# A change to a kernel

A Trainium2 kernel in raw Bass. Each change is traced through the code before it is run; then its result is given, and at the end why.

## The inputs

From the reference program:

~~~python
kernel_name = 'mk_decoder_preln_d2_seqx_r8_778fd9'
~~~

The reference program's inputs, by name, type and shape:

~~~text
x: float32 [128, 64, 128]
ctx_1024: float32 [128, 64, 128]
mask_Bx1xS2_bk0: bool [128, 1, 64]
L0_attn_wq: float32 [128, 128]
L0_attn_bq: float32 [128]
L0_attn_wk: float32 [64, 128]
L0_attn_bk: float32 [64]
L0_attn_wv: float32 [64, 128]
L0_attn_bv: float32 [64]
L0_attn_wo: float32 [128, 128]
L0_attn_bo: float32 [128]
L0_attn_ln_g: float32 [128]
L0_attn_ln_b: float32 [128]
L0_xattn_Wq: float32 [128, 128]
L0_xattn_bq: float32 [128]
L0_xattn_Wk: float32 [128, 128]
L0_xattn_bk: float32 [128]
L0_xattn_Wv: float32 [128, 128]
L0_xattn_bv: float32 [128]
L0_xattn_We: float32 [128, 256]
L0_xattn_be: float32 [128]
L0_ffn_gamma: float32 [128]
L0_ffn_beta: float32 [128]
L0_ffn_w_q: float32 [2048, 128]
L0_ffn_keys: float32 [8, 32, 2, 128]
L0_ffn_key_in: float32 [1024, 128]
L0_ffn_key_out: float32 [1024, 128]
L1_attn_q_w: float32 [128, 128]
L1_attn_q_b: float32 [128]
L1_attn_k_w: float32 [128, 128]
L1_attn_k_b: float32 [128]
L1_attn_v_w: float32 [128, 128]
L1_attn_v_b: float32 [128]
L1_attn_o_w: float32 [128, 128]
L1_attn_o_b: float32 [128]
L1_xattn_W_out: float32 [128, 128]
L1_xattn_scale: float32 []
L1_xattn_log_C: float32 []
L1_ffn_router_w: float32 [128, 8]
L1_ffn_up_w: float32 [8, 128, 512]
L1_ffn_down_w: float32 [8, 512, 128]
~~~

## The kernel

This version passes the check below. Parts that the changes do not touch are left out, as marked.

~~~python
from contextlib import ExitStack
import numpy as np
import concourse.bass as bass
from concourse import mybir
P = 128
SEQ = 64
HEADS = 16
DH = P // HEADS
PAIRS = HEADS // 2
SETS = 2
PER_SET = HEADS // SETS
PARTS = 3
# ... lines 13 to 50 left out
    def before(self, n, base=0):
# ... lines 52 to 58 left out
def need(eng, sem, value):
    if isinstance(value, int) and value <= 0:
        return
    eng.wait_ge(sem, value)
# ... lines 63 to 79 left out
def build(nc, x, ctxT, ctx, mask, consts, rows, cols, wq0, wk0, wv0, wo0, xWq, xWk, xWvT, xWeT, wqk, keysT, key_inT,
          key_out, wq1, wk1, wv1, wo1, wout, scal, router, up, down, out):
    NT = x.shape[0] // P
    NG = NT // GROUP
    with ExitStack() as es:
        def sb(name, shape, dt=F32):
            return es.enter_context(nc.sbuf_tensor(name, shape, dt))
        def sem(name):
            return es.enter_context(nc.semaphore(name))
# ... lines 89 to 106 left out
        rs = sb("rstd", [P, NT])
        t64 = sb("t64", [P, 8, NT])
        sc = sb("scalars", [P, 32])
# ... lines 110 to 238 left out
        psG = ps[:, 4:6, :].rearrange("p b (c d) -> p (b c) d", d=P)
        psH = ps[:, 6:8, :].rearrange("p b (c d) -> p (b c) d", d=P)
        psM = bank(6, 0)
        psSim = ps[:, 7, :]
        psU = [ps[:, 2 * n:2 * n + 2, :].rearrange("p b (c d) -> p (b c) d", d=DUO * P) for n in range(RING)]
        psD, psGB = [bank(4 + n, 0, DUO * P) for n in range(2)], bank(6, 0, DUO * P)
        GB = Mk[:, :].rearrange("p (u n) -> p u n", u=2)
        gates_of = t64[:, 0:8, :].rearrange("p n t -> p (n t)")[:, 0:2 * DUO * 2 * MOE].rearrange("p (u t n) -> p u t n", u=2, t=DUO)
        psGT = ps[0:2 * MOE, 7, DUO * P:2 * DUO * P]
        psB = bank(7, 0, DUO * P).rearrange("p (t d) -> p t d", t=DUO)
        cTv = cT[:, :].rearrange("p (t b q) -> p t b q", b=2, q=SEQ)
        cTt = cT[:, :].rearrange("p (t d) -> p t d", d=P)
        xTt = xT_all.rearrange("p (t d) -> p t d", d=P)
        cT_duo = cT[:, :].rearrange("p (t d) -> p t d", d=DUO * P)
        xs_duo = xs[:, :, :].rearrange("p (s t) d -> p s t d", t=DUO)
        xs_g, o_g, xT_g, cT_g = by_group(xs), by_group(o_all), by_group(xTt), by_group(cTt)
        rs_g, mean_g = group_cols(rs[:, :]), group_cols(mv[:, 0, :])
        loaded, ctx_loaded, tables, experts_in, stored = sem("loaded"), sem("ctxT_loaded"), sem("tables_loaded"), sem("experts_loaded"), sem("stored")
        X_PARTS = 4
        x_in = [sem(f"x_part{n}_in") for n in range(X_PARTS)]
        ctx_in = [sem("ctx_tile0_in"), sem("ctx_tile1_in")]
# ... lines 260 to 266 stand in the diff
        s_done, mx_ready, less_max, probs_ready = sem("scores_done"), sem("max_ready"), sem("less_max"), sem("probs_ready")
        turned, turned_ready = sem("probsT_done"), sem("probsT_ready")
        sT_done, tanh_done, pv_done = sem("scoresT_done"), sem("tanh_done"), sem("pv_done")
        rec_ready, o_ready, oT_done, oT_ready = sem("rec_ready"), sem("o_ready"), sem("oT_done"), sem("oT_ready")
        y_done, y_used = sem("y_done"), sem("y_used")
        x_added, x_seen = sem("x_added"), sem("x_seen")
        ln_step, ln_gain, ln_ready, squares_done = sem("ln_step"), sem("ln_gain"), sem("ln_ready"), sem("squares_done")
        o_seen, xT_seen, sim_seen, ln_seen, y_seen, pe_seen = sem("o_seen"), sem("xT_seen"), sem("sim_seen"), sem("ln_seen"), sem("y_seen"), sem("pe_seen")
        e_done, vT_done, e_ready, vT_ready, v_raw, v_ready = (
            sem("e_done"), sem("vT_done"), sem("e_ready"), sem("vT_ready"), sem("v_raw"), sem("v_ready"))
        xs_done, xmx_ready, nmx_ready, p_ready, pT_raw, pT_ready, xo_done, rden_ready, xrec_ready = (
            sem("xscores_done"), sem("xmax_ready"), sem("xnegmax_ready"), sem("xprobs_ready"), sem("xprobsT_raw"),
            sem("xprobsT_ready"), sem("xout_done"), sem("rden_ready"), sem("xrec_ready"))
        bn_done = sem("bn_done")
        xb_ready, sim_done, v8_ready, d_ready, ex_ready = (
            sem("xb_ready"), sem("sim_done"), sem("v8_ready"), sem("d_ready"), sem("ex_ready"))
        t8_ready, z_ready, rz_ready = sem("t8_ready"), sem("z_ready"), sem("rz_ready")
        ee_ready, ep_ready, ww_ready, g_part = sem("ee_ready"), sem("ep_ready"), sem("ww_ready"), sem("g_part")
        cd_ready, cd_seen = sem("cd_ready"), sem("cd_seen")
        h_done, h_ready, hg_ready, m_done = sem("h_done"), sem("h_ready"), sem("hg_ready"), sem("m_done")
        y_used_x, y_used_m = sem("xout_used"), sem("memory_used")
        lg_done, lg_ready, lg_less_max, le_ready = sem("lg_done"), sem("lg_ready"), sem("lg_less_max"), sem("le_ready")
        a_step, a_split, w_step, w_split = sem("a_step"), sem("a_split"), sem("w_step"), sem("w_split")
        d_step, d_split, pick_ready, g_turned, gT_ready, g_ready = sem("d_step"), sem("d_split"), sem("pick_ready"), sem("gates_turned_done"), sem("gates_turned_ready"), sem("gates_taken")
        up_done, hid_ready, h_up_ready, h_split, down_done = (
            sem("up_done"), sem("hidden_ready"), sem("hidden_up_ready"), sem("hidden_split"), sem("down_done"))
        gb_done, gb_ready = sem("gates_spread_done"), sem("gates_spread_ready")
        prod_ready, acc_done, back_done, out_ready = sem("prod_ready"), sem("acc_done"), sem("back_done"), sem("out_ready")
# ... lines 295 to 304 left out
        def _(sp):
            loads = [
# ... lines 307 to 311 left out
                (mask4[:, :], mask), (sc[:, 0:2], scal),
# ... lines 313 to 319 left out
            for dst, src in loads:
                sp.dma_start(dst, src).then_inc(loaded, 16)
# ... lines 322 to 335 left out
            ov = out.rearrange("(t p) d -> p t d", p=P)
            parts = 4
            for n in range(parts):
                a, b = n * NT // parts, (n + 1) * NT // parts
                sp.wait_ge(out_ready, b // DUO)
                sp.dma_start(ov[:, a:b, :], xs[:, a:b, :]).then_inc(stored, 16)
            sp.wait_ge(stored, 16 * parts)
        @block.gpsimd
        def _(pool):
            pool.memset(ones[:, :], 1.0).then_inc(ones_ready, 1)
            own_head = C("own_head").unsqueeze(1).unsqueeze(3).to_broadcast([P, SETS, PER_SET, SEQ])
            def spread(base):
                def seg(T):
                    u = T.u
                    if base == ATTN["cross1"]:
                        pool.wait_ge(aT_ready, T.now(NORM["cross1"]))
                        need(pool, sT_done, T.before(2))
                    else:
                        pool.wait_ge(kc_ready, T.now(base))
                        need(pool, s_done, T.step(SETS, -SETS, base))
                    pool.tensor_tensor(KX[:, u].rearrange("p g (h k) -> p g h k", h=PER_SET),
# ... lines 357 to 364 stand in the diff
                pool.wait_ge(ln_step, T.now())
                pool.sem_inc(ln_seen, 1)
                pool.tensor_tensor(o, o, R("g0").unsqueeze(1).to_broadcast([P, GROUP, P]), ALU.mult).then_inc(ln_gain, 1)
                pool.wait_ge(ln_gain, T.now())
# ... lines 369 to 379 stand in the diff
                best = EX[:, T.u, NS:].rearrange("p (n k) -> p n k", k=TOPK)
                need(pool, t8_ready, T.before(1))
                pool.tensor_tensor(CD.rearrange("p h (i j) -> p h i j", i=TOPK),
                                   best[:, 0:PH].unsqueeze(3).to_broadcast([P, PH, TOPK, TOPK]),
                                   best[:, PH:].unsqueeze(2).to_broadcast([P, PH, TOPK, TOPK]), ALU.mult).then_inc(cd_ready, 1)
            def outer(first, last):
                def seg(T):
                    pool.wait_ge(ex_ready, T.now())
                    for h in range(first, last):
                        a, b = NKEY * h, NKEY * (PH + h)
                        need(pool, ww_ready, T.step(PH, h + 1 - HRING))
                        pool.tensor_tensor(EE[:, h % HRING, :].rearrange("p (i j) -> p i j", i=NKEY),
                                           EX[:, T.u, a:a + NKEY].unsqueeze(2).to_broadcast([P, NKEY, NKEY]),
                                           EX[:, T.u, b:b + NKEY].unsqueeze(1).to_broadcast([P, NKEY, NKEY]),
# ... lines 394 to 403 stand in the diff
            pool.wait_ge(d_step, 1)
            pool.tensor_tensor(d_low[:, :, :, :], down_w, d_up[:, :, :, :].bitcast(F32), ALU.subtract).then_inc(d_split, 1)
        @block.scalar
        def _(act):
            act.wait_ge(loaded, 16 * N_LOADS)
            act.activation(sc[:, 2:3], sc[:, 1:2], ACT.Exp).then_inc(bound_ready, 1)
            act.wait_ge(folds_done, 1)
# ... lines 411 to 419 stand in the diff
                    need(act, projected, T.before(2, projected_base))
                    act.activation(aT[:, T.u, :], psA, ACT.Copy).then_inc(aT_ready, 1)
                return seg
            def exps(base):
                def seg(T):
                    act.wait_ge(less_max, T.step(SETS, SETS, base))
                    act.activation(PQ[:, T.u, :], PQ[:, T.u, :], ACT.Exp).then_inc(probs_ready, 1)
                return seg
            def copy_probsT(base, half):
                def seg(T):
                    act.wait_ge(turned, T.step(2, half + 1, base))
                    if half == 0:
                        need(act, pv_done, T.before(2, base))
                    act.activation(PT[:, T.u, half * 512:half * 512 + 512], psPT[:, half, :], ACT.Copy).then_inc(turned_ready, 1)
                return seg
            def copy_k(base):
                def seg(T):
                    act.wait_ge(k_done, T.now(base))
                    need(act, kx_ready, T.before(2, base))
                    for g in range(SETS):
                        ins = act.activation(KC[:, T.u, g, :], psKc[:, g, :], ACT.Identity, bias=bk_s[:, g:g + 1])
                    ins.then_inc(kc_ready, 1)
                return seg
            def copy_q(base):
                def seg(T):
                    act.wait_ge(q_done, T.now(base))
                    need(act, s_done, T.step(SETS, -SETS, base))
                    for g in range(SETS):
                        for b in range(2):
                            part = slice(SEQ * b, SEQ * b + SEQ)
                            ins = act.activation(QB[part, T.u, g, part], psQ[part, g, :], ACT.Identity, bias=bq_s[part, g:g + 1])
                    ins.then_inc(qb_ready, 1)
                return seg
            def copy_oT(base):
                def seg(T):
                    act.wait_ge(oT_done, T.now(base))
# ... lines 456 to 468 stand in the diff
                for t in range(GROUP):
# ... lines 470 to 482 stand in the diff
                need(act, e_done, T.before(2))
                act.activation(aTg[:, T.u], psAx, ACT.Copy).then_inc(aT_ready, 1)
            def entangle(T):
                u = T.u
                act.wait_ge(e_done, T.now())
                need(act, xs_done, T.before(2))
                act.activation(ent[:, u], psE, ACT.Tanh, bias=sc[:, 12:13]).then_inc(e_ready, 1)
                act.wait_ge(vT_done, T.now())
                need(act, v_raw, T.before(2))
                act.activation(VT[:, u], psVT, ACT.Identity, bias=K("xbv")).then_inc(vT_ready, 1)
            def x_exps(T):
                u = T.u
                act.wait_ge(v_raw, T.now())
                need(act, xo_done, T.before(2))
                act.activation(Vt[:, u], psVx, ACT.Copy).then_inc(v_ready, 1)
                act.wait_ge(nmx_ready, T.now())
                need(act, pT_raw, T.before(2))
                need(act, rden_ready, T.before(2))
                for b in range(2):
                    part = slice(SEQ * b, SEQ * b + SEQ)
                    ins = act.activation(PB[part, u, :, part], SX[part, u], ACT.Exp, scale=XSCALE)
                ins.then_inc(p_ready, 1)
            def copy_pT(T):
                act.wait_ge(pT_raw, T.now())
# ... lines 507 to 518 stand in the diff
                act.activation(xb[:, T.u, :], xTt[:, T.t, :], ACT.Identity, scale=sc[:, 13:14], bias=sc[:, 14:15])\
                    .then_inc(xb_ready, 1)
            def key_exps(T):
                act.wait_ge(d_ready, T.now())
                act.activation(EX[:, T.u, :], EX[:, T.u, :], ACT.Exp).then_inc(ex_ready, 1)
            def shares(first, last):
                def seg(T):
                    act.wait_ge(rz_ready, T.now())
                    for h in range(first, last):
                        act.wait_ge(ee_ready, T.step(PH, h + 1))
                        need(act, ww_ready, T.step(PH, h + 1 - 2))
                        act.activation(psEP[h % 2], EE[:, h % HRING, :], ACT.Copy, scale=RZ[:, T.u, h:h + 1]).then_inc(ep_ready, 1)
                return seg
            def hidden(T):
                act.wait_ge(h_done, T.now())
# ... lines 534 to 545 stand in the diff
                act.wait_ge(sT_done, T.now())
                need(act, pv_done, T.before(2, b2))
                act.activation(PT[:, T.u, :], psST, ACT.Tanh, scale=sc[:, 3:4]).then_inc(tanh_done, 1)
            def bounded_exps(T):
                act.wait_ge(tanh_done, T.now())
                act.activation(PT[:, T.u, :], PT[:, T.u, :], ACT.Exp, scale=sc[:, 2:3], bias=tile_col(mbias[:, :], T))\
                    .then_inc(probs_ready, 1)
            def copy_q_as_is(T):
                act.wait_ge(aT_raw, T.now(NORM["cross1"]))
# ... lines 555 to 561 stand in the diff
            def keep_aT(T):
                act.wait_ge(aT_raw, T.now(NORM["routing"]))
                need(act, lg_done, T.before(2))
                act.activation(cT_g[:, T.t], psAg[T.u], ACT.Copy)
                act.activation(aTg[:, T.u], psAg[T.u], ACT.Copy).then_inc(aT_ready, 1)
            staggered(nc, act, NG, [(1, keep_aT)])
            act.wait_ge(lg_less_max, 1)
            act.activation(le, le, ACT.Exp).then_inc(le_ready, 1)
            act.wait_ge(phase, PHASE["experts"])
            def gelu(T, e):
                n = e % RING
                act.wait_ge(up_done, T.step(MOE, e + 1))
                need(act, h_split, T.step(MOE, e + 1 - RING))
                act.activation(hid[n], psU[n], ACT.Gelu_apprx_tanh).then_inc(hid_ready, 1)
            def upper_half(T, e):
                n = e % RING
                act.wait_ge(hid_ready, T.step(MOE, e + 1))
                need(act, down_done, T.step(MOE, e + 1 - RING))
                act.activation(h_up[:, n], hid[n], ACT.Copy).then_inc(h_up_ready, 1)
            def keep_gates(T, e):
                act.wait_ge(gb_done, T.step(MOE, e + 1))
                need(act, prod_ready, T.step(MOE, e - 1))
# ... lines 584 to 594 left out
        def _(pe):
            pe.wait_ge(loaded, 16 * N_LOADS)
            pe.wait_ge(ones_ready, 1)
            pe.wait_ge(quantised, 1)
            pe.matmul(bank(3, 0, 4), ones[:, :], sc[:, 4:8], start=True, stop=True).then_inc(sums_done, 1)
# ... lines 600 to 721 left out
            def out_project(ready, rbase, base, src, w, shared=None):
                def seg(T):
                    pe.wait_ge(ready, T.now(rbase))
                    need(pe, y_used, T.before(1, base))
                    if shared is not None:
                        sem, n, sbase = shared
                        pe.wait_ge(sem, T.ahead(n, sbase, NT))
                    pe.matmul(psY, src(T.u), w, start=True, stop=True).then_inc(y_done, 1)
# ... lines 730 to 878 left out
            def down_project(T, e):
# ... lines 880 to 883 left out
                pe.matmul(psGB, pick[0:2 * MOE, e:e + 1].to_broadcast([2 * MOE, P]), gT[0:2 * MOE, T.u, :], start=True, stop=True)\
# ... lines 885 to 893 left out
                pe.wait_ge(acc_done, T.step(MOE, MOE))
                pe.wait_ge(gT_ready, T.ahead(2, 0, NT // DUO))
                need(pe, out_ready, T.before(1))
                for t in range(DUO):
                    ins = pe.transpose(psB[:, t, :], acc[:, T.u, t * P:t * P + P], ident)
                ins.then_inc(back_done, 1)
            def ups(e):
                return lambda T: up_project(T, e)
            def downs(e):
                return lambda T: down_project(T, e)
            def between(first, last):
                def seg(T):
                    for e in range(first, last):
                        up_project(T, e)
                        down_project(T, e - RING)
                return seg
            pe.wait_ge(pick_ready, 1)
            pe.wait_ge(w_split, 1)
            pe.wait_ge(d_split, 1)
            staggered(nc, pe, NT // DUO, [(1, ups(0)), (2, downs(MOE - 2)), (1, ups(1)), (2, downs(MOE - 1)), (0, turn_gates),
                                          (1, between(2, 6)), (2, back), (1, between(6, MOE))])
# ... lines 915 to 926 stand in the diff
                dve.tensor_reduce(t64[:, 3, first:last], xs[:, first:last, :], X, ALU.max)
                dve.tensor_reduce(t64[:, 4, first:last], xs[:, first:last, :], X, ALU.min)
                def input_stats(T):
                    dve.bn_stats(st_all[:, T.t + first, :], xs[:, T.t + first, :])
                staggered(nc, dve, last - first, [(0, input_stats)])
            dve.wait_ge(loaded, 16 * N_LOADS)
            quant = ((wq0_s, P * P), (wk0_s, 2 * SEQ * P), (small[:, WV0, :], 2 * SEQ * P),
                     (small[:, WO0, :], P * P))
            for n, (w, count) in enumerate(quant):
                dve.tensor_reduce(sc[:, 4 + n:5 + n], w, X, ALU.add, apply_absolute_value=True)
                dve.drain()
            dve.sem_inc(quantised, 1)
            dve.wait_ge(sums_done, 1)
            for n, (w, count) in enumerate(quant):
                dve.tensor_scalar(sc[:, 16 + n:17 + n], bank(3, n, 1), 1.0 / count, 1e-5, ALU.mult, ALU.max)
            dve.drain()
            dve.reciprocal(sc[:, 20:24], sc[:, 16:20])
            dve.tensor_scalar(sc[:, 24:25], sc[:, 16:17], HSCALE, None, ALU.mult)
            dve.drain()
            for n, (w, count) in enumerate(quant):
                dve.tensor_scalar(w, w, sc[:, 20 + n:21 + n], MAGIC, ALU.mult, ALU.add)
                dve.drain()
                dve.tensor_scalar(w, w, -MAGIC, 1.0, ALU.add, ALU.min)
                dve.drain()
                if n < 3:
                    dve.tensor_scalar(w, w, -1.0, sc[:, 24:25] if n == 0 else sc[:, 16 + n:17 + n], ALU.max, ALU.mult)
# ... lines 953 to 960 left out
            dve.tensor_tensor(sc[:, 12:13], bank(4, 0, 1), K("xbe"), ALU.add)
            dve.tensor_scalar(sc[:, 3:4], sc[:, 0:1], HSCALE, None, ALU.mult)
            dve.tensor_copy(mbias[:, :], mask4[:, :].bitcast(U8))
            dve.wait_ge(bound_ready, 1)
            dve.drain()
            dve.tensor_scalar(mbias[:, :], mbias[:, :], NEG, sc[:, 2:3], ALU.mult, ALU.subtract)
            dve.wait_ge(folds_ready, 1)
            def blank_values(name):
                for u in range(2):
                    dve.tensor_copy(VB[:, u, :], C(name))
                dve.memset(QB[:, :, :, :], 0.0)
            def bias_columns(bq, bk):
                dve.tensor_copy(bq_s[:, :], K(bq))
                dve.tensor_copy(bk_s[:, :], K(bk))
            dve.drain()
            dve.memset(sc[:, 25:26], -MAGIC)
            blank_values("vones_pairs")
            bias_columns("bq0", "bk0")
            def row_moments():
                dve.drain()
                even, odd = st_all[:, :, 1], st_all[:, :, 4]
                dve.tensor_tensor(mv[:, 0, :], even, odd, ALU.add)
                dve.tensor_tensor(t64[:, 0, :], even, odd, ALU.subtract)
                dve.tensor_tensor(mv[:, 1, :], st_all[:, :, 2], st_all[:, :, 5], ALU.add)
                dve.drain()
                dve.tensor_scalar(mv[:, 0, :], mv[:, 0, :], 0.5, None, ALU.mult)
                dve.scalar_tensor_tensor(out=t64[:, 0, :], in0=t64[:, 0, :], scalar=0.25, in1=t64[:, 0, :], op0=ALU.mult, op1=ALU.mult)
                dve.drain()
                dve.scalar_tensor_tensor(out=mv[:, 1, :], in0=mv[:, 1, :], scalar=1.0 / P, in1=t64[:, 0, :], op0=ALU.mult, op1=ALU.add)
# ... lines 990 to 996 stand in the diff
            dve.drain()
# ... lines 998 to 1004 stand in the diff
                dve.tensor_tensor(t64[:, 7, :], largest, factor, ALU.mult)
                dve.drain()
                dve.tensor_scalar(t64[:, 7, :], t64[:, 7, :], 1e-5, 1.0 / 127.0, ALU.max, ALU.mult)
                dve.drain()
                dve.reciprocal(t64[:, 4, :], t64[:, 7, :])
                if back is None:
                    dve.tensor_copy(s_in[:, 1, :], t64[:, 7, :])
                else:
                    dve.tensor_scalar(s_in[:, 1, :], t64[:, 7, :], back, None, ALU.mult)
                dve.drain()
                dve.tensor_tensor(s_in[:, 0, :], t64[:, 4, :], factor, ALU.mult)
                dve.drain()
            quant_factors(t64[:, 3, :], rs[:, :])
            dve.sem_inc(phase, 1)
            def quantised_rows(T):
                u = T.u
                need(dve, aT_raw, T.before(2, NORM["attn0"]))
                dve.tensor_scalar(xn[:, u, :], xs[:, T.t, :], tile_col(mv[:, 0, :], T), tile_col(s_in[:, 0, :], T), ALU.subtract, ALU.mult)\
                    .then_inc(xn_step, 1)
                dve.wait_ge(xn_step, T.step(2, 1))
                dve.tensor_scalar(xn[:, u, :], xn[:, u, :], MAGIC, -MAGIC, ALU.add, ALU.add).then_inc(xn_step, 1)
# ... lines 1026 to 1035 left out
            def normed_rows(base):
                def seg(T):
                    need(dve, aT_raw, T.before(2, base))
                    dve.tensor_scalar(xn[:, T.u, :], xs[:, T.t, :], tile_col(mv[:, 0, :], T), tile_col(rs[:, :], T), ALU.subtract, ALU.mult)\
# ... lines 1040 to 1060 left out
            def less_maxima(base, g):
                def seg(T):
# ... lines 1063 to 1065 left out
                    dve.tensor_tensor(set_of(PQ, T.u, g), psS[:, heads, :],
                                      mx[:, T.u, heads].unsqueeze(2).to_broadcast([P, PER_SET, SEQ]), ALU.subtract).then_inc(less_max, 1)
                return seg
            def normalised(base, obase):
                def seg(T):
                    u = T.u
                    dve.wait_ge(pv_done, T.now(base))
                    dve.reciprocal(rec[:, u, 0:HEADS], psOq[:, :, DH]).then_inc(rec_ready, 1)
# ... lines 1074 to 1077 left out
                    dve.tensor_tensor(to.rearrange("p (h d) -> p h d", h=HEADS), psOq[:, :, 0:DH],
                                      rec[:, u, 0:HEADS].unsqueeze(2).to_broadcast([P, HEADS, DH]), ALU.mult).then_inc(o_ready, 1)
                return seg
            st_g = by_group(st_all[:, :, :])
            def stats_of_new(T):
                dve.drain()
# ... lines 1084 to 1086 left out
                def seg(T):
                    u = T.u
                    dve.wait_ge(y_done, T.now(base))
                    if bias is None:
                        dve.tensor_tensor(xs[:, T.t, :], psY, xs[:, T.t, :], ALU.add).then_inc(y_used, 1)
                        stats_of_new(T)
                        return
                    if scale is None:
                        dve.tensor_tensor(ytmp[:, u, :], psY, bias, ALU.add).then_inc(y_used, 1)
                    else:
                        dve.scalar_tensor_tensor(out=ytmp[:, u, :], in0=psY, scalar=tile_col(scale[:, :], T), in1=bias, op0=ALU.mult,
                                                 op1=ALU.add).then_inc(y_used, 1)
                    dve.wait_ge(y_used, T.now(base))
                    dve.tensor_tensor(xs[:, T.t, :], xs[:, T.t, :], ytmp[:, u, :], ALU.add)
                    stats_of_new(T)
                return seg
            def output_stats(T):
                dve.wait_ge(o_ready, T.now())
                dve.sem_inc(o_seen, 1)
                dve.bn_stats(st_all[:, T.t, :], o_all[:, T.t, :])
            b0 = ATTN["attn0"]
            staggered(nc, dve, NT, [(5, normalised(b0, None)), (3, maxima(b0, 0)), (3, maxima(b0, 1)), (3, less_maxima(b0, 0)), (3, less_maxima(b0, 1)),
# ... lines 1109 to 1115 stand in the diff
                    o = o_g[:, T.t, t, :]
                    ins = dve.tensor_scalar(o, o, mean_g[:, T.t, t:t + 1], rs_g[:, T.t, t:t + 1], ALU.subtract, ALU.mult)
                ins.then_inc(ln_step, 1)
            def output_max(T):
                dve.wait_ge(ln_ready, T.now())
                dve.tensor_reduce(group_cols(t64[:, 3, :])[:, T.t], o_g[:, T.t], X, ALU.max, apply_absolute_value=True)
            staggered(nc, dve, NG, [(0, output_norm), (3, output_max)])
            dve.wait_ge(squares_done, NT)
# ... lines 1124 to 1130 stand in the diff
            def quantised_output(T):
                u = T.u
                need(dve, aT_raw, T.before(2, NORM["out0"]))
                for t in range(GROUP):
                    ins = dve.tensor_scalar(xng[:, u, t, :], o_g[:, T.t, t, :], quant_g[:, T.t, t:t + 1], MAGIC, ALU.mult, ALU.add)
                ins.then_inc(xn_ready, 1)
            def scaled_projection(T):
                dve.wait_ge(y_done, T.now(PROJ["out0"]))
                need(dve, x_added, T.before(2))
                for t in range(GROUP):
                    ins = dve.scalar_tensor_tensor(out=yg[:, T.u, t, :], in0=psYg[T.u][:, t, :], scalar=back_g[:, T.t, t:t + 1],
                                                   in1=R("bo0"), op0=ALU.mult, op1=ALU.add)
                ins.then_inc(y_used, 1)
            def stats_of_added(T):
                dve.wait_ge(x_added, T.now())
                dve.sem_inc(x_seen, 1)
                for t in range(GROUP):
# ... lines 1148 to 1154 stand in the diff
            def x_maxima(T):
                u = T.u
                dve.wait_ge(xs_done, T.now())
                dve.tensor_reduce(xden[:, 0, u, :], psSx, X, ALU.max).then_inc(xmx_ready, 1)
                dve.wait_ge(xmx_ready, T.now())
                need(dve, p_ready, T.before(2))
                dve.tensor_tensor(SX[:, u], psSx, xden[:, 0, u, :].unsqueeze(2).to_broadcast([P, GROUP, SEQ]), ALU.subtract)\
                    .then_inc(nmx_ready, 1)
            def x_sums(T):
                u = T.u
                dve.wait_ge(p_ready, T.now())
                dve.tensor_reduce(xden[:, 1, u, :], PB[:, u], X, ALU.add).then_inc(rden_ready, 1)
                dve.wait_ge(rden_ready, T.now())
                dve.reciprocal(xden[:, 2, u, :], xden[:, 1, u, :]).then_inc(xrec_ready, 1)
            def add_cross(T):
                u = T.u
                dve.wait_ge(xrec_ready, T.now())
                dve.wait_ge(xo_done, T.now())
                for t in range(GROUP):
                    ins = dve.scalar_tensor_tensor(out=xs_g[:, T.t, t, :], in0=psXO[:, t, :], scalar=xden[:, 2, u, t:t + 1],
                                                   in1=xs_g[:, T.t, t, :], op0=ALU.mult, op1=ALU.add)
                ins.then_inc(y_used_x, 1)
                dve.drain()
                for t in range(GROUP):
# ... lines 1179 to 1185 stand in the diff
                dve.sem_inc(xT_seen, 1)
                dve.bn_stats(bnst[:, T.t, :], xT_g[:, T.t].rearrange("p t d -> p (t d)")).then_inc(bn_done, 1)
            staggered(nc, dve, NG, [(0, normed_groups(NORM["bn"])), (2, feature_stats)])
# ... lines 1189 to 1195 stand in the diff
            dve.drain()
            dve.tensor_tensor(sc[:, 14:15], K("beta"), sc[:, 29:30], ALU.subtract)
            dve.wait_ge(aT_ready, NORM["bn"] + NG)
            dve.drain()
            dve.sem_inc(phase, 1)
            sim = psSim.rearrange("p (n k) -> p n k", k=NKEY)
            def top_keys(T):
                dve.wait_ge(sim_done, T.now())
                dve.sem_inc(sim_seen, 1)
                for n in range(2 * PH):
                    ins = dve.max(V8[:, T.u, n, :], sim[:, n, :])
                ins.then_inc(v8_ready, 1)
            def less_best(T):
                u = T.u
                dve.wait_ge(v8_ready, T.now())
                need(dve, ee_ready, T.step(PH, -PH))
                dve.tensor_tensor(EX[:, u, NS:].rearrange("p (n k) -> p n k", k=TOPK), V8[:, u],
                                  V8[:, u, :, 0:1].to_broadcast([P, 2 * PH, TOPK]), ALU.subtract)
                dve.tensor_tensor(EX[:, u, 0:NS].rearrange("p (n k) -> p n k", k=NKEY), sim,
                                  V8[:, u, :, 0:1].to_broadcast([P, 2 * PH, NKEY]), ALU.subtract).then_inc(d_ready, 1)
            def top_pairs(T):
                dve.wait_ge(cd_ready, T.now())
# ... lines 1218 to 1224 left out
            def pair_shares(T):
                dve.wait_ge(z_ready, T.now())
                dve.reciprocal(RZ[:, T.u, :], Z[:, T.u, :]).then_inc(rz_ready, 1)
            def chosen(first, last):
                def seg(T):
                    for h in range(first, last):
                        dve.wait_ge(ep_ready, T.step(PH, h + 1))
                        need(dve, g_part, T.step(PH, h + 1 - HRING))
                        dve.scalar_tensor_tensor(out=WW[:, h % HRING, :], in0=EE[:, h % HRING, :], scalar=T8[:, T.u, h, TOPK - 1:TOPK],
                                                 in1=psEP[h % 2], op0=ALU.is_ge, op1=ALU.mult).then_inc(ww_ready, 1)
                return seg
            def gated(T):
                dve.wait_ge(h_ready, T.now())
                dve.wait_ge(g_part, T.step(PH, PH))
                need(dve, m_done, T.before(1))
                dve.tensor_tensor(HG, psG, HT, ALU.mult).then_inc(hg_ready, 1)
            def add_memory(T):
                dve.wait_ge(m_done, T.now())
                dve.tensor_tensor(xs[:, T.t, :], psM, xs[:, T.t, :], ALU.add).then_inc(y_used_m, 1)
                stats_of_new(T)
            staggered(nc, dve, NT, [(1, chosen(0, 1)), (2, gated), (0, top_keys), (0, less_best), (1, chosen(1, 2)), (2, add_memory),
# ... lines 1246 to 1252 stand in the diff
            dve.sem_inc(phase, 1)
            b1 = ATTN["attn1"]
            staggered(nc, dve, NT, [(5, normalised(b1, OUTT["attn1"])), (6, add_output("attn1", R("bo1"))), (3, maxima(b1, 0)), (3, maxima(b1, 1)),
# ... lines 1256 to 1262 stand in the diff
            b2 = ATTN["cross1"]
            def ctx_values(T):
                u = T.u
                dve.wait_ge(ctx_in[u], T.pair * 16 + 16)
                need(dve, pv_done, T.before(2, b2))
                for b in range(2):
                    part = slice(SEQ * b, SEQ * b + SEQ)
                    ins = dve.tensor_copy(VBh[part, u, :, b, 0:DH], ctile[part, u, :].rearrange("p (h d) -> p h d", h=HEADS))
                ins.then_inc(vb_ready, 1)
            def place_heads(T):
                u = T.u
                dve.wait_ge(k_done, T.now(b2))
                need(dve, sT_done, T.before(2))
                for b in range(2):
                    part = slice(SEQ * b, SEQ * b + SEQ)
                    ins = dve.tensor_copy(QB[part, u, :, part], psKd[part])
                ins.then_inc(qb_ready, 1)
            def normalised_heads(T):
                u = T.u
                dve.wait_ge(pv_done, T.now(b2))
                r = rec[0:SEQ, u, :].rearrange("p (h b) -> p h b", h=HEADS)
                dve.reciprocal(r, psOh[:, :, :, DH]).then_inc(rec_ready, 1)
                dve.wait_ge(rec_ready, T.now(b2))
                need(dve, oT_done, T.before(2, OUTT["cross1"]))
                dve.tensor_tensor(O[0:SEQ, u].rearrange("p b (h d) -> p h b d", h=HEADS), psOh[:, :, :, 0:DH],
                                  r.unsqueeze(3).to_broadcast([SEQ, HEADS, 2, DH]), ALU.mult).then_inc(o_ready, 1)
# ... lines 1289 to 1295 stand in the diff
                dve.tensor_copy(by_group(lg)[:, T.t], psRg[T.u])
                for t in range(GROUP):
                    ins = dve.max(l8_of[:, T.u, t, :], psRg[T.u][:, t, :])
                ins.then_inc(lg_ready, 1)
            def keep_largest(T):
                dve.wait_ge(lg_ready, T.now())
                dve.tensor_copy(by_group(l8)[:, T.t], l8_of[:, T.u])
            staggered(nc, dve, NG, [(5, keep_largest), (4, logits), (0, normed_groups(NORM["routing"]))])
            dve.drain()
            dve.tensor_tensor(le, lg, l8[:, :, 0:1].to_broadcast([P, NT, MOE]), ALU.subtract).then_inc(lg_less_max, 1)
            dve.tensor_tensor(lw, lg, l8[:, :, MOE_K - 1:MOE_K].to_broadcast([P, NT, MOE]), ALU.is_ge)
            dve.wait_ge(le_ready, 1)
            dve.drain()
            dve.tensor_tensor(lw, lw, le, ALU.mult)
            dve.drain()
            dve.tensor_reduce(lz[:, 0, :], lw, X, ALU.add)
            dve.drain()
            dve.reciprocal(lz[:, 1, :], lz[:, 0, :])
            dve.drain()
            dve.tensor_tensor(lw, lw, lz[:, 1, :].unsqueeze(2).to_broadcast([P, NT, MOE]), ALU.mult)
            dve.drain()
            dve.tensor_copy(lw_up[:, :, :], lw)
            dve.tensor_copy(pick[:, :], C("pick"))
            dve.drain()
            dve.tensor_copy(gates_at[:, :, 0:MOE], lw_up[:, :, :].bitcast(F32))
            dve.tensor_tensor(gates_at[:, :, MOE:2 * MOE], lw, lw_up[:, :, :].bitcast(F32), ALU.subtract).then_inc(pick_ready, 1)
            dve.drain()
# ... lines 1323 to 1442 left out
~~~

## The check

Each version is built for the chip and then run in the instruction-level simulator with its race detector on. The run must end, and the outputs must be finite and agree with the reference within bounds. A version can fail by a data race, a semaphore race, a deadlock, NaN or inf, wrong values, a read of memory that it has not written, or a refusal by the build. The simulator fills memory that was never written with NaN and refuses most reads of bytes that still belong to an earlier tile. The race detector takes semaphore waits and drains, with what follows from them, as order. Queue order serves between TensorE's matmuls and transposes, except in the row-tile case below; on another engine it does not order a compute instruction's write after an earlier compute instruction's read, whatever the distance. It also counts as data races, when nothing orders them, two engines on one PSUM bank and 32-partition quadrant, reads included; two matmuls from different row tiles of one tiling mode into one bank and quadrant; and two Pool instructions in which different Q7 cores both read or both write the same 16 partitions, the cores being counted from each operand's start partition. A wait on an engine's compute instruction covers its earlier compute instructions. Most reads of SBUF or PSUM bytes last written under another tensor's name are refused, padding included.

## Change 1, to the kernel above

~~~diff
--- before.py
+++ after.py
@@ -260,7 +260,7 @@
         ones_ready, sums_done, quantised, folds_done, folds_ready, bound_ready = (
             sem("ones_ready"), sem("sums_done"), sem("quantised"), sem("folds_done"), sem("folds_ready"), sem("bound_ready"))
         phase = sem("phase_ready")
-        var_ready, std_ready = sem("var_ready"), sem("std_ready")
+        var_ready, root_ready = sem("var_ready"), sem("root_ready")
         xn_step, xn_ready, aT_raw, aT_ready = sem("xn_step"), sem("xn_ready"), sem("aT_raw"), sem("aT_ready")
         q_done, k_done, v_done = sem("q_done"), sem("k_done"), sem("v_done")
         qb_ready, kc_ready, kx_ready, vb_ready = sem("qb_ready"), sem("kc_ready"), sem("kx_ready"), sem("vb_ready")
@@ -357,8 +357,16 @@
                                        KC[:, u].unsqueeze(2).to_broadcast([P, SETS, PER_SET, SEQ]), own_head, ALU.mult)\
                         .then_inc(kx_ready, 1)
                 return seg
+            pool.memset(sc[:, 31:32], -0.5).then_inc(ones_ready, 1)
+            pool.wait_ge(ones_ready, 2)
+            def roots(n, dst, width=NT):
+                pool.wait_ge(var_ready, n)
+                pool.tensor_tensor(dst, t64[:, 0, 0:width], sc[:, 31:32].to_broadcast([P, width]), ALU.pow).then_inc(root_ready, 1)
+            roots(1, rs[:, :])
+            roots(2, t64[:, 6, :])
             pool.wait_ge(phase, PHASE["attn0"])
             staggered(nc, pool, NT, [(0, spread(ATTN["attn0"]))])
+            roots(3, rs[:, :])
             pool.wait_ge(phase, PHASE["norm0"])
             def gain_and_shift(T):
                 o = o_g[:, T.t]
@@ -369,11 +377,15 @@
                 pool.sem_inc(ln_seen, 1)
                 pool.tensor_tensor(o, o, R("b0").unsqueeze(1).to_broadcast([P, GROUP, P]), ALU.add).then_inc(ln_ready, 1)
             staggered(nc, pool, NG, [(0, gain_and_shift)])
+            roots(4, t64[:, 6, :])
             def add_projection(T):
                 pool.wait_ge(y_used, T.now(PROJ["out0"]))
                 pool.sem_inc(y_seen, 1)
                 pool.tensor_tensor(xs_g[:, T.t], xs_g[:, T.t], yg[:, T.u], ALU.add).then_inc(x_added, 1)
             staggered(nc, pool, NG, [(0, add_projection)])
+            roots(5, rs[:, :])
+            roots(6, rs[:, :])
+            roots(7, sc[:, 28:29], 1)
             pool.wait_ge(phase, PHASE["memory"])
             def best_pairs(T):
                 pool.wait_ge(ex_ready, T.now())
@@ -394,10 +406,13 @@
                                            ALU.mult).then_inc(ee_ready, 1)
                 return seg
             staggered(nc, pool, NT, [(1, outer(0, 6)), (0, best_pairs), (1, outer(6, PH))])
+            roots(8, rs[:, :])
             pool.wait_ge(phase, PHASE["attn1"])
             staggered(nc, pool, NT, [(0, spread(ATTN["attn1"]))])
+            roots(9, rs[:, :])
             pool.wait_ge(phase, PHASE["cross1"])
             staggered(nc, pool, NT, [(0, spread(ATTN["cross1"]))])
+            roots(10, rs[:, :])
             pool.wait_ge(w_step, 1)
             pool.tensor_tensor(w_low[:, :, :], up_w, w_up[:, :, :].bitcast(F32), ALU.subtract).then_inc(w_split, 1)
             pool.tensor_copy(d_up[:, :, :, :], down_w).then_inc(d_step, 1)
@@ -411,9 +426,6 @@
             act.activation(small[:, A1, :], bank(0, 0), ACT.Copy)
             act.activation(small[:, A2, :], bank(0, P), ACT.Copy)
             act.activation(Mk[:, :], ps[:, 1, :], ACT.Copy).then_inc(folds_ready, 1)
-            def deviations(n, width=NT):
-                act.wait_ge(var_ready, n)
-                act.activation(t64[:, 1, 0:width], t64[:, 0, 0:width], ACT.Sqrt).then_inc(std_ready, 1)
             def copy_aT(base, projected, projected_base):
                 def seg(T):
                     act.wait_ge(aT_raw, T.now(base))
@@ -456,13 +468,10 @@
                     need(act, y_done, T.before(2, PROJ["attn1" if base == OUTT["attn1"] else "cross1"]))
                     act.activation(OT[:, T.u, :], psOT, ACT.Copy).then_inc(oT_ready, 1)
                 return seg
-            deviations(1)
-            deviations(2)
             act.wait_ge(phase, PHASE["attn0"])
             b0 = ATTN["attn0"]
             staggered(nc, act, NT, [(1, copy_aT(NORM["attn0"], v_done, b0)), (4, copy_probsT(b0, 0)), (1, copy_k(b0)),
                                     (4, copy_probsT(b0, 1)), (1, copy_q(b0)), (3, exps(b0))])
-            deviations(3)
             def squares(T):
                 act.wait_ge(ln_ready, T.now())
                 need(act, squares_done, T.step(GROUP, -GROUP))
@@ -470,13 +479,11 @@
                     act.activation(aTg[:, T.u, t, :], o_g[:, T.t, t, :], ACT.Square, accum_out=group_cols(t64[:, 2, :])[:, T.t, t:t + 1])\
                         .then_inc(squares_done, 1)
             staggered(nc, act, NG, [(0, squares)])
-            deviations(4)
             def copy_ints(T):
                 act.wait_ge(aT_raw, T.now(NORM["out0"]))
                 need(act, y_done, T.before(2, PROJ["out0"]))
                 act.activation(ints[:, T.u], psAg[T.u], ACT.Identity, bias=sc[:, 25:26]).then_inc(aT_ready, 1)
             staggered(nc, act, NG, [(1, copy_ints)])
-            deviations(5)
             act.wait_ge(phase, PHASE["cross0"])
             def copy_xnT(T):
                 act.wait_ge(aT_raw, T.now(NORM["cross0"]))
@@ -507,12 +514,10 @@
                 need(act, xo_done, T.before(2))
                 act.activation(PBT[:, T.u], psXT, ACT.Copy).then_inc(pT_ready, 1)
             staggered(nc, act, NG, [(1, copy_xnT), (3, copy_pT), (2, x_exps), (1, entangle)])
-            deviations(6)
             def keep_xT(T):
                 act.wait_ge(aT_raw, T.now(NORM["bn"]))
                 act.activation(xT_g[:, T.t], psAg[T.u], ACT.Copy).then_inc(aT_ready, 1)
             staggered(nc, act, NG, [(1, keep_xT)])
-            deviations(7, 1)
             act.wait_ge(phase, PHASE["memory"])
             def normed(T):
                 need(act, sim_done, T.before(2))
@@ -534,12 +539,10 @@
                 need(act, hg_ready, T.before(1))
                 act.activation(HT, psH, ACT.Gelu).then_inc(h_ready, 1)
             staggered(nc, act, NT, [(2, shares(0, 3)), (1, key_exps), (2, shares(3, 7)), (2, hidden), (0, normed), (2, shares(7, PH))])
-            deviations(8)
             act.wait_ge(phase, PHASE["attn1"])
             b1 = ATTN["attn1"]
             staggered(nc, act, NT, [(1, copy_aT(NORM["attn1"], v_done, b1)), (4, copy_probsT(b1, 0)), (5, copy_oT(OUTT["attn1"])),
                                     (1, copy_k(b1)), (4, copy_probsT(b1, 1)), (1, copy_q(b1)), (3, exps(b1))])
-            deviations(9)
             act.wait_ge(phase, PHASE["cross1"])
             b2 = ATTN["cross1"]
             def tanhs(T):
@@ -555,7 +558,6 @@
                 need(act, kx_ready, T.before(2, b2))
                 act.activation(KC[:, T.u], psKc, ACT.Copy).then_inc(aT_ready, 1)
             staggered(nc, act, NT, [(3, tanhs), (5, copy_oT(OUTT["cross1"])), (1, copy_q_as_is), (3, bounded_exps)])
-            deviations(10)
             act.wait_ge(phase, PHASE["routing"])
             act.wait_ge(experts_in, 32)
             act.activation(w_up[:, :, :], up_w, ACT.Copy).then_inc(w_step, 1)
@@ -915,12 +917,10 @@
         @block.vector
         def _(dve):
             seen = [0]
-            def rsqrt(dst, src, width=NT):
+            def rsqrt(src, width=NT):
                 seen[0] += 1
                 dve.tensor_scalar(t64[:, 0, 0:width], src, EPS, None, ALU.add).then_inc(var_ready, 1)
-                dve.wait_ge(std_ready, seen[0])
-                dve.reciprocal(dst, t64[:, 1, 0:width])
-                dve.drain()
+                dve.wait_ge(root_ready, seen[0])
             for n in range(X_PARTS):
                 first, last = n * NT // X_PARTS, (n + 1) * NT // X_PARTS
                 dve.wait_ge(x_in[n], 16)
@@ -990,7 +990,7 @@
                 dve.drain()
             row_moments()
             mean, var = mv[:, 0, :], mv[:, 1, :]
-            rsqrt(rs[:, :], var)
+            rsqrt(var)
             dve.tensor_tensor(t64[:, 5, :], rs[:, :], rs[:, :], ALU.mult)
             dve.tensor_tensor(t64[:, 3, :], t64[:, 3, :], mean, ALU.subtract)
             dve.tensor_tensor(t64[:, 4, :], mean, t64[:, 4, :], ALU.subtract)
@@ -998,7 +998,7 @@
             dve.tensor_tensor(t64[:, 5, :], t64[:, 5, :], var, ALU.mult)
             dve.tensor_tensor(t64[:, 3, :], t64[:, 3, :], t64[:, 4, :], ALU.max)
             dve.drain()
-            rsqrt(t64[:, 6, :], t64[:, 5, :])
+            rsqrt(t64[:, 5, :])
             dve.tensor_tensor(rs[:, :], rs[:, :], t64[:, 6, :], ALU.mult)
             dve.drain()
             def quant_factors(largest, factor, back=None):
@@ -1109,7 +1109,7 @@
                                     (5, output_stats), (3, place_v(b0, R("bv0"))),
                                     (0, quantised_rows)])
             row_moments()
-            rsqrt(rs[:, :], var)
+            rsqrt(var)
             dve.sem_inc(phase, 1)
             def output_norm(T):
                 for t in range(GROUP):
@@ -1124,7 +1124,7 @@
             dve.drain()
             dve.tensor_scalar(t64[:, 5, :], t64[:, 2, :], 1.0 / P, None, ALU.mult)
             dve.drain()
-            rsqrt(t64[:, 6, :], t64[:, 5, :])
+            rsqrt(t64[:, 5, :])
             quant_factors(t64[:, 3, :], t64[:, 6, :], sc[:, 19:20])
             dve.sem_inc(phase, 1)
             quant_g, back_g = group_cols(s_in[:, 0, :]), group_cols(s_in[:, 1, :])
@@ -1148,7 +1148,7 @@
                     dve.bn_stats(st_g[:, T.t, t, :], xs_g[:, T.t, t, :])
             staggered(nc, dve, NG, [(0, quantised_output), (3, scaled_projection), (5, stats_of_added)])
             row_moments()
-            rsqrt(rs[:, :], var)
+            rsqrt(var)
             dve.memset(PB[:, :, :], 0.0)
             dve.drain()
             dve.sem_inc(phase, 1)
@@ -1179,7 +1179,7 @@
                     dve.bn_stats(st_g[:, T.t, t, :], xs_g[:, T.t, t, :])
             staggered(nc, dve, NG, [(2, x_maxima), (3, x_sums), (4, add_cross), (0, normed_groups(NORM["cross0"]))])
             row_moments()
-            rsqrt(rs[:, :], var)
+            rsqrt(var)
             dve.sem_inc(phase, 1)
             def feature_stats(T):
                 dve.wait_ge(aT_ready, T.now(NORM["bn"]))
@@ -1189,7 +1189,7 @@
             dve.wait_ge(bn_done, NG)
             dve.bn_aggr(sc[:, 26:28], bnst[:, :, :].rearrange("p t s -> p (t s)"))
             dve.drain()
-            rsqrt(sc[:, 28:29], sc[:, 27:28], 1)
+            rsqrt(sc[:, 27:28], 1)
             dve.tensor_tensor(sc[:, 13:14], sc[:, 28:29], K("gamma"), ALU.mult)
             dve.drain()
             dve.tensor_tensor(sc[:, 29:30], sc[:, 26:27], sc[:, 13:14], ALU.mult)
@@ -1246,7 +1246,7 @@
                                     (1, chosen(2, 6)), (0, top_pairs), (0, pair_sums), (1, chosen(6, 7)), (0, pair_shares),
                                     (1, chosen(7, PH))])
             row_moments()
-            rsqrt(rs[:, :], var)
+            rsqrt(var)
             blank_values("vones_pairs")
             bias_columns("bq1", "bk1")
             dve.drain()
@@ -1256,7 +1256,7 @@
                                     (3, less_maxima(b1, 0)), (3, less_maxima(b1, 1)),
                                     (3, place_v(b1, R("bv1"))), (0, normed_rows(NORM["attn1"]))])
             row_moments()
-            rsqrt(rs[:, :], var)
+            rsqrt(var)
             blank_values("vones_heads")
             dve.drain()
             dve.sem_inc(phase, 1)
@@ -1289,7 +1289,7 @@
             staggered(nc, dve, NT, [(6, add_output("cross1", None)), (3, ctx_values), (0, normed_rows(NORM["cross1"])),
                                     (2, place_heads), (4, normalised_heads)])
             row_moments()
-            rsqrt(rs[:, :], var)
+            rsqrt(var)
             dve.sem_inc(phase, 1)
             def logits(T):
                 dve.wait_ge(lg_done, T.now())
~~~

### Trace

1. Hunks in diff order.
- Semaphore `std_ready` becomes `root_ready`; the count is unchanged.
- Pool gains `memset(sc[:, 31:32], -0.5)` with an increment of `ones_ready`, a wait for 2, the helper `roots`, and `roots(1, rs)` and `roots(2, t64[:, 6, :])`; `roots(3)` stands after the attn0 spread.
- Pool gains `roots(4, t64[:, 6, :])` after `gain_and_shift`, then `roots(5)`, `roots(6)` and `roots(7, sc[:, 28:29], 1)` after `add_projection`.
- Pool gains `roots(8)` after the memory loop, `roots(9)` after attn1, `roots(10)` after cross1.
- ACT loses `deviations` and its ten calls, with their waits on `var_ready` and writes of `t64[:, 1]`.
- DVE's `rsqrt` loses `dst`, the reciprocal and the drain, and waits on `root_ready`. Its ten calls are shortened.

2. Do the tenfold pairs match in number and destination? DVE calls in program order, with the old destination:
- 1 `rs`; 2 `t64[:, 6, :]`; 3 `rs` (norm0); 4 `t64[:, 6, :]` (after squares); 5 `rs` (before cross0).
- 6 `rs` (before bn); 7 `sc[:, 28:29]`, width 1; 8 `rs` (after memory); 9 `rs` (after attn1); 10 `rs` (after cross1).

The `roots` calls give the same destinations for n = 1 to 10, and `seen[0]` counts 1 to 10. Each call raises `var_ready` once and `root_ready` once.

3. Does Pool's place in its program block anything? Trip 1: DVE raises `var_ready` to 1 and waits `root_ready` >= 1; Pool needs only its own memsets. Call 2 is alike, and only then does DVE raise `phase` for attn0, which Pool waits for next. Middle: after the norm0 phase Pool runs `gain_and_shift` for NG groups and parks in `roots(4)`. DVE reaches call 4 after `ln_ready` and `squares_done` at NT, all of which that finished loop feeds. `roots(5)` follows `add_projection`, and DVE's `stats_of_added` needs `x_added` from that loop. Pool has no cross0 work, so it parks in 6 and 7, and DVE raises `phase` for memory after call 7. Last: `roots(10)` precedes `pool.wait_ge(w_step, 1)`. ACT raises `w_step` only after the routing phase, which DVE raises after call 10. Pool serves `roots(10)` before it asks for `w_step`, so no cycle forms.

4. Is the constant ready and legal? `sc[:, 31:32]` is fp32 SBUF, filled by Pool's memset, and `pool.wait_ge(ones_ready, 2)` stands before its first read. The printed columns of `sc` end at 29, and the scalar DMA writes only `sc[:, 0:2]`. Uses in left-out lines cannot be judged. PE waits `ones_ready` >= 1, which the first memset meets; both increments come from Pool, in queue order, so the wait has one producing stream. Completion of either increment at or past 1 covers the memset of `ones`, as a wait on an engine's compute instruction covers its earlier compute instructions.

5. Is the `pow` operand set allowed? `t64[:, 0, 0:width]` and the broadcast of `[P, 1]` to `[P, width]` are both SBUF, the output is SBUF, all fp32 over 128 partitions. The PSUM prohibition on GpSimd is not touched. The Trainium skill does not say which engines take `pow` as a two-tensor operation; this stays a residual risk, with no line against it.

6. Is the value the same? Before: 1 / sqrt(v + EPS). Now: (v + EPS) ** -0.5. The first square root takes a variance plus EPS, the second rs^2 * var plus EPS, the fourth a mean of squares plus EPS. All bases are positive, so NaN does not arise. Rounding differs by small amounts; a quantised value on a tie could flip by one step, which was equally so with the ScalarE table. For call 7 only column 0 is written and read: `t64[:, 0, 0:1]` into `sc[:, 28:29]`, then `sc[:, 28:29] * K("gamma")`.

7. Pool now writes `rs`, which DVE reads through whole phases. Can the write of `roots(3)` meet a late DVE read from attn0? `pool.wait_ge(var_ready, 3)` rests on DVE's `tensor_scalar`, whose completion covers earlier DVE instructions. DVE's own `rs = rs * t64[:, 6]` after call 2 lies before it as well. Reads after the call follow `dve.wait_ge(root_ready, 3)`. The WAR on `t64[:, 0]`, rewritten by `row_moments`, is closed by the preceding `root_ready` wait, since Pool's read belongs to that instruction. Pool rewriting `rs` after its own older write is ordered through the same round trip.

8. What did the removed `dve.drain()` order? The reciprocal it drained no longer exists. Reaching `root_ready` n implies Pool saw `var_ready` n, so DVE's `tensor_scalar` and everything before it finished. After call 1, `t64[:, 5] = rs * rs` has its input from Pool; the next `dve.drain()` in the block precedes the multiplication by `var`. After call 2, `rs` is overwritten, and its read by `t64[:, 5] = rs * rs` was drained long before. `dve.sem_inc(phase, 1)` after calls 3, 6 and 10 is a sequencer increment, but it follows the `root_ready` wait, and no engine instruction stands between, so nothing unfinished is published.

9. ACT's waits on `var_ready` are gone. Does an ACT stage start too early?
- `squares` overwrites `aTg` and `t64[:, 2]`; it waits `ln_ready`, which comes from Pool after `ln_step`, which DVE raises after call 3.
- `copy_ints` waits `aT_raw` at the out0 base, raised only by transposes of `xng`, written after call 4.
- `keep_xT` waits `aT_raw` at the bn base, after call 6.
- The stages after 2, 5, 7, 8, 9 and 10 wait `phase`, raised after the matching call.

Each remaining wait carries the lost one.

10. The mirror question: DVE's `std_ready` wait also covered all earlier ACT work. Which DVE writes leaned on that?
- After call 5, `memset(PB)`: ACT's last `copy_ints` fed PE, whose `y_done` DVE took in `scaled_projection`.
- After calls 8 and 9, `blank_values` clears `QB`, and `bias_columns` rewrites `bq_s` and `bk_s` after 8. ACT's `copy_q` writes of attn1 raise `qb_ready` for the scores, and the last ACT stage, `copy_oT`, feeds the projection whose `y_done` `add_output` waits for. That covers the whole ACT queue.
- Memory's last ACT stages feed `chosen` through `ep_ready` and `gated` through `h_ready`.
- After call 7, ACT's `keep_xT` is covered by `dve.wait_ge(aT_ready, NORM["bn"] + NG)`, and `sc[:, 13:15]` is not among the columns ACT read in cross0.
- After call 3, attn0's last ACT stage, `copy_probsT`, feeds `pv_done` in `normalised`.

The PE waits in between are partly left out, but these products are its inputs.

11. `t64[:, 1]` loses its writer. No printed line reads it; `gates_of` covers row 0 of `t64` only in the experts phase, after call 10 and its `root_ready` wait, so Pool's read of `t64[:, 0]` is ended.

12. Weighing: no fault was met. The riskiest new access is Pool's write of `rs` against DVE reads of the previous phase, closed by `pool.wait_ge(var_ready, n)` on one side and `dve.wait_ge(root_ready, seen[0])` on the other. What remains is the builder's view of `ALU.pow` on Pool and an unseen use of `sc[:, 31:32]`. The forecast is a pass.

Verdict before the run: it passes the check (chance of passing: 86 in 100).

### Result

The version passed the check. It also gave the right result on a Trainium2 chip.

## Why change 1 passed

A near version failed with a data race:

~~~text
RaceCondition: Single-core race (core 0)
WRITE(scalars) without proper synchronization with prior op WRITE(scalars) which is Pool instruction #6, but this WRITE is only synchronized with Pool instructions through #5.
Prior Instruction I-133 :  PL Memset out=[dt.float32@scalars_set+24:[[32, 128], [1, 1]]] mode=Const constant=3204448256  update:S[ones_ready]++1
[cut]
~~~

From that version to this one:

~~~diff
--- before.py
+++ after.py
@@ -358,9 +358,9 @@
                         .then_inc(kx_ready, 1)
                 return seg
-            pool.memset(sc[:, 24:25], -0.5).then_inc(ones_ready, 1)
+            pool.memset(sc[:, 31:32], -0.5).then_inc(ones_ready, 1)
             pool.wait_ge(ones_ready, 2)
             def roots(n, dst, width=NT):
                 pool.wait_ge(var_ready, n)
-                pool.tensor_tensor(dst, t64[:, 0, 0:width], sc[:, 24:25].to_broadcast([P, width]), ALU.pow).then_inc(root_ready, 1)
+                pool.tensor_tensor(dst, t64[:, 0, 0:width], sc[:, 31:32].to_broadcast([P, width]), ALU.pow).then_inc(root_ready, 1)
             roots(1, rs[:, :])
             roots(2, t64[:, 6, :])
~~~

The easiest place to break was the new constant's home in `sc`, a tile that DVE, ACT, Pool and the scalar DMA all use. Pool's `memset(sc[:, 31:32], -0.5)` runs early, with no wait on DVE. It is safe because no printed line other than the `pow` operand names column 31: the DMA fills `sc[:, 0:2]`, and the highest other printed column is 29.

The near version put the -0.5 in `sc[:, 24:25]`. DVE writes that column with `dve.tensor_scalar(sc[:, 24:25], sc[:, 16:17], HSCALE, None, ALU.mult)`. At that point DVE has waited for `sums_done`, and the only printed wait on Pool that PE makes before it raises that is `pe.wait_ge(ones_ready, 1)`, which Pool's first memset meets. So DVE is ordered behind the memset of `ones`, not behind the next one. The message says this: the write is synchronized "only ... through #5", while the -0.5 memset is Pool instruction #6. It names I-133 at `scalars_set+24`; the other write is not named, and is likely that `tensor_scalar`.

The deciding rule, from the message and the check, is that two engines' writes to the same bytes need a wait or drain chain. Column 31 removes the shared bytes. The `root_ready` and `var_ready` round trip orders the rest.

The trace in hindsight. The forecast was right. Step 4 decided it, by listing the columns of `sc` and finding 31 free among the printed lines; it rested partly on left-out lines. It did not note that `ones_ready` >= 1 leaves the second memset unordered with DVE's early work; step 12 ranked `rs` as riskier.

Step 8 holds: no engine instruction stands between the wait and `dve.sem_inc(phase, 1)` after calls 3, 6 and 10, and two printed `dve.drain()` lines lie between the read of `rs` by `t64[:, 5] = rs * rs` and call 2. 

Step 10 rested partly on left-out PE waits. The pass settles the doubt over `ALU.pow` on Pool, in the build and on the chip, and the doubt over unseen uses of column 31.

To carry over. When a change parks a constant in a column of a shared scratch tile, list every writer of that column on all engines, and check which count of the semaphore the other engines wait for, since a wait met by the first increment does not cover the second instruction.
